# Splitting the last tile of the final neighbour sum into four column quarters, with per-quarter statistics

A Trainium2 kernel in raw Bass, reviewed for correctness before it was run.

## The reference

~~~python
import numpy as np
import jax
import jax.numpy as jnp
def _softmax(x, axis=-1):
    return jax.nn.softmax(x, axis=axis)
def _gelu(x):
    return jax.nn.gelu(x, approximate=True)
def _silu(x):
    return jax.nn.silu(x)
def _sigmoid(x):
    return jax.nn.sigmoid(x)
def _layernorm(x, axis=-1, eps=1e-05):
    m = jnp.mean(x, axis=axis, keepdims=True)
    v = jnp.var(x, axis=axis, keepdims=True)
    return (x - m) / jnp.sqrt(v + eps)
def _scatter_add(tgt, idx, src, axis=0):
    return tgt.at[idx].add(src)
def _segment_sum(src, seg, n):
    return jax.ops.segment_sum(src, seg, n)
kernel_name = 'mk_gnn_resnorm_d4_gnn_r8_872fdf'
def setup_inputs(seed: int=0):
    np.random.seed(seed)
    _w = jnp.asarray
    def _rec_inputs():
        import jax
        import jax.numpy as jnp
        _gk = jax.random.key(seed)
        x = -7.329e-05 + 0.9999 * jax.random.normal(jax.random.fold_in(_gk, 1), (1250, 1024), jnp.float32)
        _s = jax.random.randint(jax.random.fold_in(_gk, 2), (10000,), 0, 1250, jnp.int32)
        _d = jax.random.randint(jax.random.fold_in(_gk, 3), (10000,), 0, 1250, jnp.int32)
        _loop = jnp.arange(1250, dtype=jnp.int32)
        src = jnp.concatenate([_s, _d, _loop])
        dst = jnp.concatenate([_d, _s, _loop])
        _o = jnp.argsort(dst, stable=True)
        src = src[_o]
        dst = dst[_o]
        edge_weight = -0.000130211 + 0.031236 * jax.random.normal(jax.random.fold_in(_gk, 13), (21250,), jnp.float32)
        return (x, src, dst, edge_weight)
    x, src, dst, edge_weight = _rec_inputs()
    def _L0_gnn_setup():
        import jax, jax.numpy as jnp
        import numpy as np
        INDIM = 1024
        OUTDIM = 1024
        NNZ = 8192
        N = 6250
        key = jax.random.key(seed)
        k1, k2, k3, k4, k5 = jax.random.split(key, 5)
        x = jax.random.normal(k1, (N, INDIM), dtype=jnp.float32)
        stdv = np.sqrt(6.0 / (INDIM + OUTDIM))
        nnz_weight = jax.random.uniform(k2, (NNZ,), dtype=jnp.float32, minval=-stdv, maxval=stdv)
        bias = jax.random.normal(k3, (OUTDIM,), dtype=jnp.float32) * 0.02
        row = jax.random.randint(k4, (NNZ,), 0, OUTDIM, dtype=jnp.int64)
        col = jax.random.randint(k5, (NNZ,), 0, INDIM, dtype=jnp.int64)
        edge_index = jnp.stack([row, col])
        return {'x': x, 'nnz_weight': nnz_weight, 'bias': bias, 'edge_index': edge_index}
    _L0_gnn_all = _L0_gnn_setup()
    _L0_gnn_in = {k: v for k, v in _L0_gnn_all.items() if k in ('bias',)}
    del _L0_gnn_all
    def _L1_gnn_setup():
        import jax, jax.numpy as jnp
        import numpy as np
        N = 2500
        E = 40000
        IN = 1024
        HID = 256
        H = 4
        D = HID // H
        OUT = 1024
        EPS = 1e-06
        NEG_SLOPE = 0.2
        key = jax.random.key(seed)
        ks = jax.random.split(key, 8)
        x = jax.random.normal(ks[0], (N, IN), dtype=jnp.float32)
        edge_index = jax.random.randint(ks[1], (2, E), 0, N, dtype=jnp.int64)
        s = 0.02
        return {'x': x, 'edge_index': edge_index, 'rms_w': jnp.ones((IN,), dtype=jnp.float32), 'W_down': jax.random.normal(ks[2], (IN, HID), dtype=jnp.float32) * s, 'Wl': jax.random.normal(ks[3], (HID, HID), dtype=jnp.float32) * s, 'Wr': jax.random.normal(ks[4], (HID, HID), dtype=jnp.float32) * s, 'att': jax.random.normal(ks[5], (H, D), dtype=jnp.float32) * s, 'W_up': jax.random.normal(ks[6], (HID, OUT), dtype=jnp.float32) * s}
    _L1_gnn_all = _L1_gnn_setup()
    _L1_gnn_in = {k: v for k, v in _L1_gnn_all.items() if k in ('rms_w', 'W_down', 'Wl', 'Wr', 'att', 'W_up')}
    del _L1_gnn_all
    def _L2_gnn_setup():
        import jax, jax.numpy as jnp
        import numpy as np
        N_NODES = 1250
        N_EDGES = 20000
        DIM = 1024
        key = jax.random.key(seed)
        k1, k2, k3 = jax.random.split(key, 3)
        x = jax.random.normal(k1, (N_NODES, DIM), dtype=jnp.float32)
        edge_index = jax.random.randint(k2, (2, N_EDGES), 0, N_NODES, dtype=jnp.int64)
        W = jax.random.normal(k3, (DIM, DIM), dtype=jnp.float32) * (1.0 / np.sqrt(DIM))
        b = jnp.zeros((DIM,), dtype=jnp.float32)
        return {'x': x, 'edge_index': edge_index, 'W': W, 'b': b}
    _L2_gnn_all = _L2_gnn_setup()
    _L2_gnn_in = {k: v for k, v in _L2_gnn_all.items() if k in ('W', 'b')}
    del _L2_gnn_all
    def _L3_gnn_setup():
        import jax, jax.numpy as jnp
        import numpy as np
        N_NODES = 3125
        N_EDGES = 50000
        D = 1024
        def _sage_layer(h, edge_src, edge_dst, deg_inv, W_self, W_neigh, b):
            msg = h[edge_src]
            agg = jax.ops.segment_sum(msg, edge_dst, num_segments=h.shape[0])
            mean = agg * deg_inv[:, None]
            return h @ W_self + mean @ W_neigh + b
        key = jax.random.key(seed)
        ks = jax.random.split(key, 8)
        s = 1.0 / np.sqrt(D)
        return {'x': jax.random.normal(ks[0], (N_NODES, D), dtype=jnp.float32), 'edge_src': jax.random.randint(ks[1], (N_EDGES,), 0, N_NODES, dtype=jnp.int32), 'edge_dst': jax.random.randint(ks[2], (N_EDGES,), 0, N_NODES, dtype=jnp.int32), 'W_self0': jax.random.normal(ks[3], (D, D), dtype=jnp.float32) * s, 'W_neigh0': jax.random.normal(ks[4], (D, D), dtype=jnp.float32) * s, 'b0': jnp.zeros((D,), dtype=jnp.float32), 'W_self1': jax.random.normal(ks[5], (D, D), dtype=jnp.float32) * s, 'W_neigh1': jax.random.normal(ks[6], (D, D), dtype=jnp.float32) * s, 'b1': jnp.zeros((D,), dtype=jnp.float32)}
    _L3_gnn_all = _L3_gnn_setup()
    _L3_gnn_in = {k: v for k, v in _L3_gnn_all.items() if k in ('W_self0', 'W_neigh0', 'b0', 'W_self1', 'W_neigh1', 'b1')}
    del _L3_gnn_all
    return {'x': x, 'src': src, 'dst': dst, 'edge_weight': edge_weight, 'L0_gnn_bias': _L0_gnn_in['bias'], 'L1_gnn_rms_w': _L1_gnn_in['rms_w'], 'L1_gnn_W_down': _L1_gnn_in['W_down'], 'L1_gnn_Wl': _L1_gnn_in['Wl'], 'L1_gnn_Wr': _L1_gnn_in['Wr'], 'L1_gnn_att': _L1_gnn_in['att'], 'L1_gnn_W_up': _L1_gnn_in['W_up'], 'L2_gnn_W': _L2_gnn_in['W'], 'L2_gnn_b': _L2_gnn_in['b'], 'L3_gnn_W_self0': _L3_gnn_in['W_self0'], 'L3_gnn_W_neigh0': _L3_gnn_in['W_neigh0'], 'L3_gnn_b0': _L3_gnn_in['b0'], 'L3_gnn_W_self1': _L3_gnn_in['W_self1'], 'L3_gnn_W_neigh1': _L3_gnn_in['W_neigh1'], 'L3_gnn_b1': _L3_gnn_in['b1']}
def reference(x, src, dst, edge_weight, L0_gnn_bias, L1_gnn_rms_w, L1_gnn_W_down, L1_gnn_Wl, L1_gnn_Wr, L1_gnn_att, L1_gnn_W_up, L2_gnn_W, L2_gnn_b, L3_gnn_W_self0, L3_gnn_W_neigh0, L3_gnn_b0, L3_gnn_W_self1, L3_gnn_W_neigh1, L3_gnn_b1):
    import jax
    import jax.numpy as jnp
    def _L0_gnn_ref(x, nnz_weight, bias, edge_index):
        import jax, jax.numpy as jnp
        import numpy as np
        INDIM = 1024
        OUTDIM = 1024
        NNZ = 8192
        N = 6250
        row, col = (edge_index[0], edge_index[1])
        W = jnp.zeros((OUTDIM, INDIM), dtype=nnz_weight.dtype).at[row, col].add(nnz_weight)
        return x @ W.T + bias
    def _L1_gnn_ref(x, edge_index, rms_w, W_down, Wl, Wr, att, W_up):
        import jax, jax.numpy as jnp
        import numpy as np
        N = 2500
        E = 40000
        IN = 1024
        HID = 256
        H = 4
        D = HID // H
        OUT = 1024
        EPS = 1e-06
        NEG_SLOPE = 0.2
        n = x.shape[0]
        ms = jnp.mean(jnp.square(x), axis=-1, keepdims=True)
        x = x * jax.lax.rsqrt(ms + EPS) * rms_w
        x = x @ W_down
        loop = jnp.arange(n, dtype=edge_index.dtype)
        src = jnp.concatenate([edge_index[0], loop])
        dst = jnp.concatenate([edge_index[1], loop])
        xl = (x @ Wl).reshape(n, H, D)
        xr = (x @ Wr).reshape(n, H, D)
        msg = xl[src] + xr[dst]
        act = jnp.where(msg > 0, msg, NEG_SLOPE * msg)
        e = jnp.einsum('ehd,hd->eh', act, att)
        m = jax.ops.segment_max(e, dst, num_segments=n)
        p = jnp.exp(e - m[dst])
        denom = jax.ops.segment_sum(p, dst, num_segments=n)
        alpha = p / (denom[dst] + 1e-16)
        out = jax.ops.segment_sum(alpha[..., None] * xl[src], dst, num_segments=n)
        out = out.reshape(n, HID)
        return out @ W_up
    def _L2_gnn_ref(x, edge_index, W, b):
        import jax, jax.numpy as jnp
        import numpy as np
        N_NODES = 1250
        N_EDGES = 20000
        DIM = 1024
        n = x.shape[0]
        loops = jnp.arange(n, dtype=edge_index.dtype)
        src = jnp.concatenate([edge_index[0], loops])
        dst = jnp.concatenate([edge_index[1], loops])
        deg = jax.ops.segment_sum(jnp.ones_like(dst, dtype=x.dtype), dst, num_segments=n)
        dinv = jnp.where(deg > 0, jax.lax.rsqrt(deg), jnp.zeros_like(deg))
        norm = dinv[src] * dinv[dst]
        h = x @ W
        msg = h[src] * norm[:, None]
        out = jax.ops.segment_sum(msg, dst, num_segments=n) + b
        return jax.nn.relu(out)
    def _L3_gnn_ref(x, edge_src, edge_dst, W_self0, W_neigh0, b0, W_self1, W_neigh1, b1):
        import jax, jax.numpy as jnp
        import numpy as np
        N_NODES = 3125
        N_EDGES = 50000
        D = 1024
        def _sage_layer(h, edge_src, edge_dst, deg_inv, W_self, W_neigh, b):
            msg = h[edge_src]
            agg = jax.ops.segment_sum(msg, edge_dst, num_segments=h.shape[0])
            mean = agg * deg_inv[:, None]
            return h @ W_self + mean @ W_neigh + b
        N = x.shape[0]
        deg = jax.ops.segment_sum(jnp.ones_like(edge_dst, dtype=x.dtype), edge_dst, num_segments=N)
        deg_inv = 1.0 / jnp.maximum(deg, 1.0)
        h = jax.nn.relu(_sage_layer(x, edge_src, edge_dst, deg_inv, W_self0, W_neigh0, b0))
        out = _sage_layer(h, edge_src, edge_dst, deg_inv, W_self1, W_neigh1, b1)
        return out
    edge_index = jnp.stack([src, dst])
    x = _layernorm(x + _L0_gnn_ref(x, edge_weight, L0_gnn_bias, edge_index), axis=-1)
    x = _layernorm(x + _L1_gnn_ref(x, edge_index, L1_gnn_rms_w, L1_gnn_W_down, L1_gnn_Wl, L1_gnn_Wr, L1_gnn_att, L1_gnn_W_up), axis=-1)
    x = _layernorm(x + _L2_gnn_ref(x, edge_index, L2_gnn_W, L2_gnn_b), axis=-1)
    x = _layernorm(x + _L3_gnn_ref(x, src, dst, L3_gnn_W_self0, L3_gnn_W_neigh0, L3_gnn_b0, L3_gnn_W_self1, L3_gnn_W_neigh1, L3_gnn_b1), axis=-1)
    return x
_drawn_inputs = setup_inputs
def setup_inputs(seed=0):
    import zlib
    import numpy as np
    out = dict(_drawn_inputs(seed))
    spreads = {'L1_gnn_rms_w': (1.0, 0.6),
     'L2_gnn_b': (0.0, 0.1),
     'L3_gnn_b0': (0.0, 0.1),
     'L3_gnn_b1': (0.0, 0.1)}
    factors = {'L1_gnn_W_down': 3.25,
     'L1_gnn_Wl': 3.272,
     'L1_gnn_Wr': 8.0,
     'L1_gnn_att': 8.0,
     'L1_gnn_W_up': 3.268}
    for name, (base, spread) in spreads.items():
        noise = np.random.default_rng([zlib.crc32(name.encode()), seed]).standard_normal(out[name].shape)
        drawn = base * np.exp(spread * noise) if base else spread * noise
        out[name] = jnp.asarray(drawn.astype(out[name].dtype))
    for name, factor in factors.items():
        out[name] = (out[name] * factor).astype(out[name].dtype)
    return out
~~~

## The kernel before

This version passed the check below.

Parts that the change does not touch are left out, as marked.

~~~python
from contextlib import ExitStack
import concourse.bass as bass
from concourse import mybir
DT = mybir.dt
F32, F32R, I32 = DT.float32, DT.float32r, DT.int32
ALU = mybir.AluOpType
ACT = mybir.ActivationFunctionType
AX = mybir.AxisListType
P = 128
NODES, EDGES = 1250, 21250
FEAT, HID, HEADS = 1024, 256, 4
HEAD_DIM = HID // HEADS
BLOCKS = -(-NODES // P)
ROWS = BLOCKS * P
KB = FEAT // P
HALF = 512
PART = P // 2
QUAD = HALF // P
PAIR = 2 * P
SUB = 55
SUBS = -(-NODES // SUB)
SUB_TILES = 8
WINDOW = SUB_TILES * P
GROUP = 32
ROW_GROUPS = 6
FINE = 8
ROW_FINES = GROUP // FINE * ROW_GROUPS
ROW_EDGES = GROUP * ROW_GROUPS
ROUNDS = -(-P * ROW_EDGES // WINDOW)
EDGES_HELD = (ROUNDS + 1) * WINDOW + P * ROW_EDGES
CELL = 11
CELL_VIEW = 2 * P
CELL_COLS = CELL * BLOCKS
BATCH = 4
BATCHES = -(-NODES // (CELL * BATCH))
CELLS = BATCH * BATCHES
WEIGHT_BATCHES = -(-FEAT // (CELL * BATCH))
CLEARED_BY_POOL = WEIGHT_BATCHES // 2
CELL_ROUNDS = -(-P * ROW_EDGES // CELL_VIEW)
FIELDS = 3
KH = HID // P
QUADS = SUB_TILES // QUAD
FAR_EDGE = 32768.0
NO_NODE = 4 * ROWS
EPS = 1e-5
RMS_EPS = 1e-6
SLOPE = 0.2
BOUND = 40.0
BIG_ROOT = 2.0 ** 50
LINE = 16
class Memory:
    def __init__(self, nc, ctx, stage):
        self.nc, self.ctx, self.stage, self.named, self.gathered, self.gaps = nc, ctx, stage, [], [], 0
    def sb(self, name, shape, dtype=F32, side=None):
        return self.ctx.enter_context(self.nc.sbuf_tensor(f"{self.stage}_{name}", shape, dtype, side=side))
# ... lines 56 to 58 left out
    def ps(self, name, shape):
        return self.ctx.enter_context(self.nc.psum_tensor(f"{self.stage}_{name}", shape, F32))
    def sem(self, name):
        self.named.append(self.ctx.enter_context(self.nc.semaphore(f"{self.stage}_{name}")))
# ... lines 63 to 210 left out
def build_graph(nc, g, edge_fields, wt_d, w_hi, w_lo, xt_first, xt_d):
    COUNT_LAG = 1
# ... lines 213 to 217 left out
    with nc.Fori(0, rounds), ExitStack() as ctx:
# ... lines 219 to 280 left out
        def _(dve):
# ... lines 282 to 289 left out
            dve.drain()
            nc.vector.tensor_copy(part, fields[:, :, 1]).then_inc(part_made, 1)
            dve.wait_ge(fields_turned, 4)
            for n, held in enumerate((edge_key, edge_src)):
# ... lines 294 to 296 left out
            dve.drain()
            def mark(hot, held, b, width, ready):
                wide = [P, 2 * BATCH, width]
                nc.vector.tensor_tensor(
# ... lines 301 to 312 left out
            def add_counts(b):
# ... lines 314 to 316 left out
                nc.vector.tensor_tensor(held, count_ps[b % 2][:, :].rearrange("p (n a) -> p a n", a=BLOCKS),
                                        held.bitcast(F32), ALU.add).then_inc(added, 1)
            def add_weights(b):
                held = g["weights_held"][0:CELL_COLS, b, :]
                dve.wait_ge(cells_done, b + 1)
                nc.vector.tensor_tensor(held, weight_ps[b % 2][:, :], held, ALU.add).then_inc(weight_out, 1)
            def take_degrees(pair):
                dve.drain()
# ... lines 325 to 448 left out
class WeightSplit:
# ... lines 450 to 477 left out
    def wait(self, pe, k):
        pe.wait_ge(self.raw_free, k + 1)
def product(nc, out, hi, lo, split, width=FEAT):
    step = min(width, HALF)
    for k in range(split.blocks):
        split.wait(nc.tensor, k)
        for t, (x, w) in enumerate(((hi, split.hi), (hi, split.lo), (lo, split.hi))):
            for a in range(0, width, step):
# ... lines 486 to 489 left out
class Norm:
# ... lines 491 to 495 left out
    def root(self, act, nc, g, n):
        act.wait_ge(self.var_ready, n)
        nc.scalar.activation(self.rstd[:, :], self.mean_var[:, 1:2], ACT.Sqrt, bias=g["eps"][:, :])\
            .then_inc(self.std_ready, 1)
    def program(self, dve, nc, out, x, n):
        for h in range(2):
            nc.vector.bn_stats(self.stats[:, h, :], x[:, h * HALF:(h + 1) * HALF])
        dve.drain()
        nc.vector.bn_aggr(self.mean_var[:, :], self.stats[:, :, :]).then_inc(self.var_ready, 1)
        dve.wait_ge(self.std_ready, n)
        nc.vector.reciprocal(self.rstd[:, :], self.rstd[:, :])
# ... lines 507 to 509 left out
def front_stage(nc, g, io, w_hi, w_lo, xt_first, x1_d, xl_d, xr_d, loop_d, best, summed, first_src, first_got,
                dst_wide):
    EARLY, CLEAR = BLOCKS - 3, 4
    LAST_ROW, OWN_ROWS = (BLOCKS - 1) * P, 56
    with ExitStack() as ctx:
# ... lines 515 to 595 left out
        def _(sp):
# ... lines 597 to 611 left out
            def store_heads(tile):
# ... lines 613 to 616 left out
                for d, part in zip(xr_d, xr):
                    sp.dma_start(rows(d, tile), part[:, u, :].bitcast(F32)).then_inc(xr_stored[u], 16)
                sp.wait_ge(s["xr_whole"], tile + 1)
                if tile < BLOCKS - 1:
# ... lines 621 to 664 left out
            sp.wait_ge(s["last_scored"], 2 * 16 * (SUBS - LAST_ROW // SUB))
            sp.wait_ge(s["first_loaded"], 16 * (len(first_src) + 1))
            for u in range(2):
                sp.wait_ge(y_stored[u], 16 * (BLOCKS // 2))
        @block.gpsimd
        def _(pool):
# ... lines 671 to 673 left out
            pool.iota(sub_i[:, :], pattern=[[SUB, SUBS]], base=0, channel_multiplier=0).then_inc(s["counted_up"], 1)
            pool.wait_ge(s["first_loaded"], 16 * (len(first_src) + 1))
            messages_stored(pool, BLOCKS)
            gather_half(nc, first_got, first_src[0], 0, xl_d, g["first_landed"])
# ... lines 678 to 815 left out
        def _(dve):
# ... lines 817 to 827 left out
            def finish(tile):
# ... lines 829 to 834 left out
                dve.wait_ge(s["multiplied"], tile + 1)
                nc.vector.tensor_tensor(y[:, u, :], y_ps[:, :], x[:, u, :], ALU.add).then_inc(s["y_ps_free"], 1)
                dve.drain()
                norm.program(dve, nc, y[:, u, :], y[:, u, :], tile + 1).then_inc(s["normed"], 1)
            def scale_down(tile):
                u = tile % 2
# ... lines 841 to 977 left out
def attention_stage(nc, g, src_d, dst_d, xl_d, xr_d, best, summed, x1_d, mixed_d, fetched, first_src, first_got,
                    dst_wide):
    UNITS = QUADS * KH
    LAST = SUBS * UNITS
    RAWS = len(fetched.raw)
    FETCH_VISITS, SPLIT_VISITS = (4, 4, 5, 5, 6, 9, 12, 15, 18, 21), (5, 6, 8, 9, 11, 12, 14, 15, 17, 18)
    GOT = 7
    STORE_LAG, AHEAD_VISIT, AHEAD_NEEDS = 5, 17, -(-len(fetched.mixed) * P // SUB)
    rounds = nc.values_load(g["rounds"][0:1, 1:2], min_val=1, max_val=ROUNDS)
    with nc.Fori(0, rounds) as again, ExitStack() as ctx:
# ... lines 988 to 1038 left out
        AHEAD_LOADS = 16 * (len(fetched.x) + len(fetched.mixed))
        mixed_stored = m.sems("mixed_stored")
        block = m.block(gpsimd_works=True)
        def held(j, a):
            return got[(j * QUADS + a) % GOT]
        def gathered(j, a):
# ... lines 1045 to 1054 left out
        def _(sp):
            def load(j):
# ... lines 1057 to 1076 left out
                for part in range(2):
                    sp.dma_start(xr[j % 3][part * PART:part * PART + held, :].bitcast(F32),
                                 xr_d[part][j * SUB:j * SUB + held, :]).then_inc(xr_ready[j % 3], 16)
            def fetch(k):
                if k >= RAWS:
# ... lines 1082 to 1126 left out
            sp.wait_ge(nothing_stored, 16 * HEADS)
            sp.wait_ge(ahead_loaded, 16 * (len(fetched.x) + len(fetched.mixed)))
            for r in range(RAWS):
                sp.wait_ge(raw_ready[r], 16 * (len(fetched.rows) // RAWS))
            for s in range(2):
                sp.wait_ge(mixed_stored[s], 16 * ((SUBS + 1 - s) // 2))
# ... lines 1133 to 1321 left out
        def _(dve):
# ... lines 1323 to 1391 left out
            def low(n):
                k, columns = n // 2, slice(n % 2 * HALF, (n % 2 + 1) * HALF)
                dve.wait_ge(w_high_ready, n + 1)
                nc.vector.tensor_tensor(fetched.lo[k][:, columns], fetched.raw[k % RAWS][:, columns],
                                        fetched.hi[k][:, columns].bitcast(F32), ALU.subtract).then_inc(w_low_ready, 1)
            def finish_ahead():
                dve.wait_ge(ahead_loaded, AHEAD_LOADS)
# ... lines 1399 to 1405 left out
                dve.drain()
                nc.vector.bn_aggr(norm.mean_var[:, :], norm.stats[:, :, :]).then_inc(norm.var_ready, 1)
            def normalise_ahead():
                dve.wait_ge(norm.std_ready, 1)
                nc.vector.reciprocal(norm.rstd[:, :], norm.rstd[:, :])
                dve.drain()
# ... lines 1412 to 1452 left out
class Fetched:
    def __init__(self, m, io):
# ... lines 1455 to 1461 left out
        self.rows = [rows(io["L1_gnn_W_up"], k) for k in range(KH)] + [rows(io["L2_gnn_W"], k) for k in range(KB)]
        self.hi = [t[:, :] for t in self.up_hi + self.w_hi]
        self.lo = [t[:, :] for t in self.up_lo + self.w_lo]
GCN, GCN_SUM, SELF, NEIGH, HIDDEN_SUM, SELF_NEXT, NEIGH_NEXT, LAST_SUM = range(8)
def layers_stage(nc, g, io, mixed_d, x1_d, x2_d, x3_d, self_d, hidden_d, out_d, fetched):
    DENSE, SUMS, TURNED = (GCN, SELF, NEIGH, SELF_NEXT, NEIGH_NEXT), (GCN_SUM, HIDDEN_SUM, LAST_SUM), (SELF, SELF_NEXT)
    PHASES, LAST = 8, BLOCKS - 1
    MIXED_SLOTS, UP_SLOTS, UP_AHEAD, MIXED_AHEAD = len(fetched.mixed), 3, 2, 3
    SPLIT, RAWS = len(fetched.w_hi), len(fetched.raw)
    WEIGHTS = {SELF: io["L3_gnn_W_self0"], NEIGH: io["L3_gnn_W_neigh0"], SELF_NEXT: io["L3_gnn_W_self1"],
               NEIGH_NEXT: io["L3_gnn_W_neigh1"]}
    STORED = {GCN: x2_d, GCN_SUM: x3_d, SELF: self_d, HIDDEN_SUM: hidden_d, SELF_NEXT: self_d, LAST_SUM: out_d}
    NORMED = (GCN, GCN_SUM, LAST_SUM)
    BIASES = {GCN_SUM: io["L2_gnn_b"], SELF: io["L3_gnn_b0"], SELF_NEXT: io["L3_gnn_b1"]}
    EVEN, ODD = range(0, BLOCKS, 2), range(1, BLOCKS, 2)
    SIDE_LOADS = ([(GCN_SUM, 0), (SELF, 0)] + [(HIDDEN_SUM, t) for t in EVEN] + [(SELF_NEXT, 0)]
                  + [(LAST_SUM, t) for t in EVEN])
    REST_LOADS = ([(GCN_SUM, t) for t in range(BLOCKS)] + [(HIDDEN_SUM, t) for t in ODD]
                  + [(SELF_NEXT, t) for t in range(BLOCKS)] + [(LAST_SUM, t) for t in ODD])
    def unit(phase, t):
        return phase * BLOCKS + t
    def output(phase, t):
        return list(STORED).index(phase) * BLOCKS + t
    def turn_number(phase, t):
        return (0 if phase == GCN else 1 + TURNED.index(phase)) * BLOCKS + t
    def sum_number(phase, t):
        return SUMS.index(phase) * BLOCKS + t
    def raw_number(phase, k):
        return KB - SPLIT + list(WEIGHTS).index(phase) * KB + k if phase in WEIGHTS else k - SPLIT
    with ExitStack() as ctx:
        m = Memory(nc, ctx, "layers")
        parts_hi = m.sb("parts_hi", [P, BLOCKS - KH, FEAT], F32R)
        parts_lo = m.sb("parts_lo", [P, BLOCKS - KH, FEAT], F32R)
        hi = [parts_hi[:, t, :] for t in range(BLOCKS - KH)] + [t[:, :] for t in fetched.up_hi]
        lo = [parts_lo[:, t, :] for t in range(BLOCKS - KH)] + [t[:, :] for t in fetched.up_lo]
        w_hi = [t[:, :] for t in fetched.w_hi + [m.sb(f"w_hi{k}", [P, FEAT], F32R) for k in range(SPLIT, KB)]]
        w_lo = [t[:, :] for t in fetched.w_lo + [m.sb(f"w_lo{k}", [P, FEAT], F32R) for k in range(SPLIT, KB)]]
        raw = [t[:, :] for t in fetched.raw]
        x, mixed = fetched.x, fetched.mixed
        y = [m.sb(f"y{s}", [P, FEAT]) for s in range(2)]
        side = m.sb("side", [P, FEAT])
        rest = m.sb("rest", [P, FEAT])
        counts = [m.sb(f"counts{s}", [P, BLOCKS, P], F32R) for s in range(2)]
        mixed_hi = [m.sb(f"mixed_hi{s}", [P, KH, P], F32R) for s in range(2)]
        mixed_lo = [m.sb(f"mixed_lo{s}", [P, KH, P], F32R) for s in range(2)]
        norm = Norm(m)
        up_ps = m.ps("up_ps", [P, FEAT])
        turn_ps = m.ps("turn_ps", [P, KB * P])
        y_ps = [m.ps(f"y_ps{s}", [P, FEAT]) for s in range(2)]
        x_ready, counts_ready = m.sems("x_ready"), m.sems("counts_ready")
        mixed_ready, up_ready = m.sems("mixed_ready", MIXED_SLOTS), m.sems("up_ready", UP_SLOTS)
        raw_ready, y_stored = m.sems("raw_ready", RAWS), m.sems("y_stored")
        m.gathered = raw_ready + y_stored
        side_ready, side_free, rest_ready, rest_free, loop_added, half_summed, half_normed = (
            m.sem(n) for n in "side_ready side_free rest_ready rest_free loop_added half_summed half_normed".split())
        w_high_ready, w_low_ready, w_free, parts_free = (
            m.sem(n) for n in "w_high_ready w_low_ready w_free parts_free".split())
        mixed_turned, mixed_high, mixed_low, up_multiplied, up_free = (
            m.sem(n) for n in "mixed_turned mixed_high mixed_low up_multiplied up_free".split())
        turned, turned_high, turned_low, multiplied, dense_high, y_ps_free, y_ready = (
            m.sem(n) for n in "turned turned_high turned_low multiplied dense_high y_ps_free y_ready".split())
        def up_tile(t):
            return (x[0], x[1], rest)[t % UP_SLOTS][:, :]
        def mixed_turn(t):
            if t < MIXED_AHEAD:
                return y_ps[1][:, t % 2 * HALF:t % 2 * HALF + KH * P]
            return turn_ps[:, t % 2 * HALF:t % 2 * HALF + KH * P]
        def normed_up(t):
            return (x[0] if t == 0 else y[t % 2])[:, :]
        def stored(engine, phase, t):
            o = output(phase, t)
            engine.wait_ge(y_stored[o % 2], 16 * (o // 2 + 1))
        block = m.block(gpsimd_works=True)
        @block.sync
        def _(sp):
            def load_mixed(t):
                sp.wait_ge(mixed_turned, t - MIXED_SLOTS + 1)
                sp.dma_start(mixed[t % MIXED_SLOTS][:, :], rows(mixed_d, t)).then_inc(mixed_ready[t % MIXED_SLOTS], 16)
            def load_up(t):
                if t >= UP_SLOTS:
                    sp.wait_ge(up_free, t - UP_SLOTS + 1)
                if t == UP_SLOTS:
                    stored(sp, GCN, 0)
                    sp.wait_ge(turned, 1)
                sp.dma_start(up_tile(t), rows(x1_d, t)).then_inc(up_ready[t % UP_SLOTS], 16)
            def load_counts(phase, t):
                c = sum_number(phase, t)
                if c >= 2:
                    before = c - 2
                    sp.wait_ge(multiplied, unit(SUMS[before // BLOCKS], before % BLOCKS) + 1)
                sp.dma_start(counts[c % 2][:, :, :].rearrange("p b n -> p (b n)").bitcast(F32),
                             rows(g["counts_d"], t)).then_inc(counts_ready[c % 2], 16)
            def load_x(phase, t):
                n = turn_number(phase, t)
                if n - BLOCKS >= 2:
# ... lines 1557 to 1562 left out
            def load_bias(phase):
                before = SIDE_LOADS.index((phase, 0))
                if before:
                    sp.wait_ge(side_free, before)
                sp.dma_start(side[:, :], BIASES[phase].partition_broadcast(P)).then_inc(side_ready, 16)
            def load_rest(phase, t):
                before = REST_LOADS.index((phase, t))
                if before:
                    sp.wait_ge(rest_free, before)
                else:
                    sp.wait_ge(up_free, BLOCKS)
                source = GCN if phase == GCN_SUM else GCN_SUM
                stored(sp, source, t)
                sp.dma_start(rest[:, :], rows(STORED[source], t)).then_inc(rest_ready, 16)
            def load_self(phase, t):
                stored(sp, SELF if phase == HIDDEN_SUM else SELF_NEXT, t)
                if t % 2:
                    sp.wait_ge(rest_free, REST_LOADS.index((phase, t)))
                    sp.dma_start(rest[:, :], rows(self_d, t)).then_inc(rest_ready, 16)
                else:
                    sp.wait_ge(side_free, SIDE_LOADS.index((phase, t)))
                    sp.dma_start(side[:, :], rows(self_d, t)).then_inc(side_ready, 16)
            load_up(UP_SLOTS - 1)
            load_bias(GCN_SUM)
# ... lines 1587 to 1618 left out
        def _(pool):
# ... lines 1620 to 1649 left out
            for h in range(2):
                pool.wait_ge(half_normed, h + 1)
                pool.dma_start(rows(out_d, LAST)[:, h * HALF:(h + 1) * HALF], y[o % 2][:, h * HALF:(h + 1) * HALF])\
                    .then_inc(y_stored[o % 2], 16)
            for s in range(2):
                pool.wait_ge(y_stored[s], 16 * (len(STORED) * BLOCKS // 2 + (1 if s == o % 2 else 0)))
        @block.tensor
        def _(pe):
            def turn_mixed(t):
# ... lines 1659 to 1662 left out
                if t >= MIXED_AHEAD:
                    pe.wait_ge(turned_low, t - MIXED_AHEAD + 2)
                for k in range(KH):
                    last = nc.tensor.transpose(mixed_turn(t)[:, k * P:(k + 1) * P],
# ... lines 1667 to 1679 left out
            def turn(phase, t):
# ... lines 1681 to 1689 left out
                if n:
                    pe.wait_ge(turned_low, n)
                for k in range(KB):
                    last = nc.tensor.transpose(turn_ps[:, k * P:(k + 1) * P], rows_in[:, k * P:(k + 1) * P],
                                               g["ident"][:, :])
                last.then_inc(turned, 1)
            def multiply(phase, t, blocks):
                n = unit(phase, t)
                if blocks[0] == 0:
                    if phase == GCN or phase in TURNED:
                        pe.wait_ge(turned_low, turn_number(phase, t) + 1)
                    if n >= 2:
                        pe.wait_ge(y_ps_free, n - 1)
                for k in blocks:
                    if t == 0 and (phase != GCN or k >= SPLIT):
                        pe.wait_ge(w_low_ready, raw_number(phase, k) + 1)
                    for p, (rows_in, w) in enumerate(((hi, w_hi), (hi, w_lo), (lo, w_hi))):
                        for a in (0, HALF):
                            last = nc.tensor.matmul(y_ps[n % 2][:, a:a + HALF], rows_in[t][:, k * P:(k + 1) * P],
                                                    w[k][:, a:a + HALF], start=(k == 0 and p == 0),
                                                    stop=(k == KB - 1 and p == 2))
                    if phase in TURNED and t == LAST and k < KB - 1:
                        last.then_inc(w_free, 1)
                if blocks[-1] == KB - 1:
                    last.then_inc(multiplied, 1)
            def add_up(phase, t, tiles):
                n, c = unit(phase, t), sum_number(phase, t)
                if tiles[0] == 0:
                    if phase == GCN_SUM:
                        pe.wait_ge(loop_added, t + 1)
                    else:
                        pe.wait_ge(counts_ready[c % 2], 16 * (c // 2 + 1))
                    pe.wait_ge(y_ps_free, n - 1)
                for k in tiles:
                    if t == 0 and k == LAST:
                        pe.wait_ge(y_ps_free, n)
                    for part in (hi, lo):
                        for a in (0, HALF):
                            last = nc.tensor.matmul(y_ps[n % 2][:, a:a + HALF], counts[c % 2][:, k, :],
                                                    part[k][:, a:a + HALF], start=(k == 0 and part is hi),
                                                    stop=(k == LAST and part is lo))
                    if t == LAST and k == 0:
                        last.then_inc(parts_free, 1)
                if tiles[-1] == LAST:
                    last.then_inc(multiplied, 1)
            def add_up_last():
                n, c = unit(LAST_SUM, LAST), sum_number(LAST_SUM, LAST)
                pe.wait_ge(counts_ready[c % 2], 16 * (c // 2 + 1))
                pe.wait_ge(y_ps_free, n - 1)
                for a in (0, HALF):
                    for k in range(BLOCKS):
                        for part in (hi, lo):
                            last = nc.tensor.matmul(y_ps[n % 2][:, a:a + HALF], counts[c % 2][:, k, :],
                                                    part[k][:, a:a + HALF], start=(k == 0 and part is hi),
                                                    stop=(k == LAST and part is lo))
                    last.then_inc(half_summed, 1)
            def fill(n):
                for _ in range(n):
                    nc.tensor.matmul(y_ps[0][:, 0:HALF], fetched.up_hi[0][:, 0:P], fetched.up_lo[0][:, 0:HALF],
                                     start=True, stop=True)
            pe.sem_inc(mixed_turned, 1)
            pe.sem_inc(up_multiplied, 1)
            turn_mixed(1)
            turn(GCN, 0)
            turn_mixed(2)
            fill(4)
            multiply_up(1)
            for t in range(BLOCKS):
                multiply(GCN, t, range(KB // 2))
                if t + UP_AHEAD < BLOCKS:
                    multiply_up(t + UP_AHEAD)
                if t < LAST:
                    turn(GCN, t + 1)
                multiply(GCN, t, range(KB // 2, KB))
                if t + MIXED_AHEAD < BLOCKS:
                    turn_mixed(t + MIXED_AHEAD)
            for phase in range(1, PHASES):
                for t in range(BLOCKS):
                    if (phase, t) == (LAST_SUM, LAST):
                        add_up_last()
                    elif phase in SUMS:
                        add_up(phase, t, range(BLOCKS // 2))
                        if t == LAST and phase + 1 in TURNED:
                            turn(phase + 1, 0)
                        add_up(phase, t, range(BLOCKS // 2, BLOCKS))
                    else:
                        multiply(phase, t, range(KB // 2))
                        if phase in TURNED and t < LAST:
                            turn(phase, t + 1)
                        multiply(phase, t, range(KB // 2, KB))
        @block.scalar
        def _(act):
            load_table(nc, g, ACT.Sqrt)
            def weight_high(phase, k):
                r = raw_number(phase, k)
                if r >= RAWS:
                    act.wait_ge(raw_ready[r % RAWS], 16 * (r // RAWS))
                if phase in TURNED:
                    act.wait_ge(multiplied, unit(phase - 1, 0))
                elif phase != GCN and k < KB - 1:
                    act.wait_ge(w_free, TURNED.index(phase - 1) * (KB - 1) + k + 1)
                elif phase != GCN:
                    act.wait_ge(multiplied, unit(phase, 0))
                nc.scalar.activation(w_hi[k], raw[r % RAWS], ACT.Copy).then_inc(w_high_ready, 1)
            def take_mixed(t):
# ... lines 1795 to 1799 left out
            def take_turned(phase, t):
                act.wait_ge(turned, turn_number(phase, t) + 1)
                if phase == GCN and t >= BLOCKS - KH:
                    act.wait_ge(up_multiplied, BLOCKS)
                if phase in TURNED and t == 0:
                    act.wait_ge(parts_free, TURNED.index(phase) + 1)
                elif phase in TURNED:
                    act.wait_ge(multiplied, unit(phase, 0))
                nc.scalar.activation(hi[t], turn_ps[:, :], ACT.Copy).then_inc(turned_high, 1)
            def take_dense(phase, t):
                n = unit(phase, t)
                act.wait_ge(multiplied, n + 1)
                scale = g["root"][:, t:t + 1] if phase == GCN else 1.0
                nc.scalar.activation(hi[t], y_ps[n % 2][:, :], ACT.Copy, scale=scale).then_inc(dense_high, 1)
            act.sem_inc(mixed_high, 1)
            act.sem_inc(norm.std_ready, 1)
            take_mixed(1)
            take_turned(GCN, 0)
# ... lines 1818 to 1845 left out
        def _(dve):
# ... lines 1847 to 1856 left out
            def take_turned(phase, t):
                dve.wait_ge(turned_high, turn_number(phase, t) + 1)
                nc.vector.tensor_tensor(lo[t], turn_ps[:, :], hi[t].bitcast(F32), ALU.subtract).then_inc(turned_low, 1)
            def take_dense(phase, t):
                n = unit(phase, t)
                dve.wait_ge(dense_high, (DENSE.index(phase) // 2) * BLOCKS + t + 1)
                scale = g["root"][:, t:t + 1] if phase == GCN else 1.0
                nc.vector.scalar_tensor_tensor(out=lo[t], in0=y_ps[n % 2][:, :], scalar=scale, in1=hi[t].bitcast(F32),
                                               op0=ALU.mult, op1=ALU.subtract).then_inc(y_ps_free, 1)
            def add_loops(t):
                dve.wait_ge(counts_ready[t % 2], 16 * (t // 2 + 1))
                nc.vector.tensor_tensor(counts[t % 2][:, t, :], counts[t % 2][:, t, :].bitcast(F32), g["ident"][:, :],
                                        ALU.add).then_inc(loop_added, 1)
            def output_slot(phase, t):
                o = output(phase, t)
                if o >= 2:
                    dve.wait_ge(y_stored[o % 2], 16 * (o // 2))
                if 2 <= o < BLOCKS + 2:
                    dve.wait_ge(turned, o - 1)
                return y[o % 2][:, :]
            def normalise(phase, t, out):
                norm.program(dve, nc, out, out, NORMED.index(phase) * BLOCKS + t + 1).then_inc(y_ready, 1)
            def finish_up(t):
                out = output_slot(GCN, t)
                if t >= len(x):
                    dve.wait_ge(up_ready[t % UP_SLOTS], 16 * (t // UP_SLOTS + (1 if t % UP_SLOTS == len(x) else 0)))
                dve.wait_ge(up_multiplied, t + 1)
                nc.vector.tensor_tensor(out, up_ps[:, :], up_tile(t), ALU.add).then_inc(up_free, 1)
                dve.drain()
                normalise(GCN, t, out)
            def finish_gcn(t):
                n = unit(GCN_SUM, t)
                out = output_slot(GCN_SUM, t)
                dve.wait_ge(side_ready, 16 * (SIDE_LOADS.index((GCN_SUM, 0)) + 1))
                dve.wait_ge(rest_ready, 16 * (REST_LOADS.index((GCN_SUM, t)) + 1))
                dve.wait_ge(multiplied, n + 1)
                nc.vector.scalar_tensor_tensor(out=out, in0=y_ps[n % 2][:, :], scalar=g["root"][:, t:t + 1],
                                               in1=side[:, :], op0=ALU.mult, op1=ALU.add).then_inc(y_ps_free, 1)
                dve.drain()
                if t == LAST:
                    dve.sem_inc(side_free, 1)
                nc.vector.scalar_tensor_tensor(out=out, in0=out, scalar=0.0, in1=rest[:, :], op0=ALU.max,
                                               op1=ALU.add).then_inc(rest_free, 1)
                dve.drain()
                normalise(GCN_SUM, t, out)
            def finish_self(phase, t):
                n = unit(phase, t)
                out = output_slot(phase, t)
                dve.wait_ge(side_ready, 16 * (SIDE_LOADS.index((phase, 0)) + 1))
                dve.wait_ge(multiplied, n + 1)
                nc.vector.tensor_tensor(out, y_ps[n % 2][:, :], side[:, :], ALU.add).then_inc(y_ps_free, 1)
                dve.drain()
                if t == LAST:
                    dve.sem_inc(side_free, 1)
                if phase == SELF_NEXT:
                    dve.wait_ge(rest_ready, 16 * (REST_LOADS.index((phase, t)) + 1))
                    nc.vector.tensor_tensor(out, out, rest[:, :], ALU.add).then_inc(rest_free, 1)
                    dve.drain()
                dve.sem_inc(y_ready, 1)
            def finish_sum(phase, t):
                n = unit(phase, t)
                out = output_slot(phase, t)
                if t % 2:
                    dve.wait_ge(rest_ready, 16 * (REST_LOADS.index((phase, t)) + 1))
                    own = rest
                else:
                    dve.wait_ge(side_ready, 16 * (SIDE_LOADS.index((phase, t)) + 1))
                    own = side
                dve.wait_ge(multiplied, n + 1)
                nc.vector.scalar_tensor_tensor(out=out, in0=y_ps[n % 2][:, :], scalar=g["inverse"][:, t:t + 1],
                                               in1=own[:, :], op0=ALU.mult, op1=ALU.add).then_inc(y_ps_free, 1)
                dve.drain()
                dve.sem_inc(rest_free if t % 2 else side_free, 1)
                if phase == HIDDEN_SUM:
                    nc.vector.tensor_scalar(out, out, 0.0, None, ALU.max).then_inc(y_ready, 1)
                else:
                    normalise(phase, t, out)
            def finish_last():
                n, number = unit(LAST_SUM, LAST), len(NORMED) * BLOCKS
                out = output_slot(LAST_SUM, LAST)
                dve.wait_ge(rest_ready, 16 * (REST_LOADS.index((LAST_SUM, LAST)) + 1))
                for h in range(2):
                    columns = slice(h * HALF, (h + 1) * HALF)
                    dve.wait_ge(half_summed, h + 1)
                    nc.vector.scalar_tensor_tensor(out=out[:, columns], in0=y_ps[n % 2][:, columns],
                                                   scalar=g["inverse"][:, LAST:LAST + 1], in1=rest[:, columns],
                                                   op0=ALU.mult, op1=ALU.add)
                    dve.drain()
                    nc.vector.bn_stats(norm.stats[:, h, :], out[:, columns])
                dve.drain()
                nc.vector.bn_aggr(norm.mean_var[:, :], norm.stats[:, :, :]).then_inc(norm.var_ready, 1)
                dve.wait_ge(norm.std_ready, number)
                nc.vector.reciprocal(norm.rstd[:, :], norm.rstd[:, :])
                dve.drain()
                for h in range(2):
                    columns = slice(h * HALF, (h + 1) * HALF)
                    nc.vector.tensor_scalar(out[:, columns], out[:, columns], norm.mean_var[:, 0:1], norm.rstd[:, :],
                                            ALU.subtract, ALU.mult).then_inc(half_normed, 1)
            dve.sem_inc(mixed_low, 1)
            dve.sem_inc(up_free, 1)
            dve.sem_inc(norm.var_ready, 1)
            dve.sem_inc(y_ready, 1)
            take_mixed(1)
            take_turned(GCN, 0)
            take_mixed(2)
            weight_low(GCN, SPLIT)
            finish_up(1)
            for k in range(SPLIT + 1, KB):
                weight_low(GCN, k)
            for t in range(BLOCKS):
                if t < LAST:
                    take_turned(GCN, t + 1)
                if t + UP_AHEAD < BLOCKS:
                    finish_up(t + UP_AHEAD)
                else:
                    add_loops(t + UP_AHEAD - BLOCKS)
                take_dense(GCN, t)
                if t + MIXED_AHEAD < BLOCKS:
                    take_mixed(t + MIXED_AHEAD)
            for phase in range(1, PHASES):
                for t in range(BLOCKS):
                    if phase in SUMS and t == LAST and phase + 1 in TURNED:
                        take_turned(phase + 1, 0)
                    if phase == GCN_SUM:
                        finish_gcn(t)
                    if (phase, t) == (LAST_SUM, LAST):
                        finish_last()
                    elif phase in (HIDDEN_SUM, LAST_SUM):
                        finish_sum(phase, t)
                    if phase + 1 in TURNED and t < KB:
                        weight_low(phase + 1, t)
                    if phase == GCN_SUM and t + 2 < BLOCKS:
                        add_loops(t + 2)
                    if phase in TURNED and t < LAST:
                        take_turned(phase, t + 1)
                    if phase in TURNED and t == LAST:
                        for k in range(KB):
                            weight_low(phase + 1, k)
                    if phase in TURNED:
                        finish_self(phase, t)
                    if phase in (NEIGH, NEIGH_NEXT):
                        take_dense(phase, t)
def graph_layers(nc, io, out):
    def dram(name, shape):
        return nc.dram_tensor(name, shape, F32, kind="Internal").ap()
    x1_d, x2_d, x3_d = (dram(f"x{n}_d", [ROWS, FEAT]) for n in (1, 2, 3))
    self_d, hidden_d = dram("self_d", [ROWS, FEAT]), dram("hidden_d", [ROWS, FEAT])
    xl_d, mixed_d = dram("xl_d", [ROWS, HID]), dram("mixed_d", [ROWS, HID])
    xr_d = [dram(f"xr_{x}_d", [ROWS, HID]) for x in ("hi", "lo")]
    loop_d = dram("loop_d", [ROWS, HEADS])
    wt_d = dram("wt_d", [WEIGHT_BATCHES * BATCH * CELL, ROWS])
# ... lines 2008 to 2067 left out
def kernel(**inputs):
# ... lines 2069 to 2072 left out
    def pad(a, size, value):
        return np.concatenate([a, np.full(size - a.shape[0], value, a.dtype)])
    def columns(a):
        return np.ascontiguousarray(a.reshape(-1, P).T)
    dst_held = pad(edges["dst"], EDGES_HELD, NO_NODE)
# ... lines 2078 to 2096 left out
    io = {n: nc.dram_tensor(f"in_{n}", a.shape, mybir.dt.from_np(a.dtype), kind="ExternalInput").ap()
          for n, a in arrays.items()}
    out = nc.dram_tensor("out", (ROWS, FEAT), F32, kind="ExternalOutput").ap()
# ... lines 2100 to 2103 left out
~~~

## The change

The last output tile has nothing behind it to overlap with, so its addition, statistics and store form the kernel's tail. The change cuts the tile's sum into four 256-column quarters instead of two 512-column halves, each in its own PSUM bank. VectorE can then scale, add and take `bn_stats` of one quarter while TensorE sums the next. The two extra banks come from `turn_ps`, which is idle by then, and the four statistics go into a new `last_stats` buffer that one `bn_aggr` folds.

~~~diff
--- before.py
+++ after.py
@@ -1504,23 +1504,27 @@
         counts = [m.sb(f"counts{s}", [P, BLOCKS, P], F32R) for s in range(2)]
         mixed_hi = [m.sb(f"mixed_hi{s}", [P, KH, P], F32R) for s in range(2)]
         mixed_lo = [m.sb(f"mixed_lo{s}", [P, KH, P], F32R) for s in range(2)]
         norm = Norm(m)
+        last_stats = m.sb("last_stats", [P, FEAT // PAIR, 6])
         up_ps = m.ps("up_ps", [P, FEAT])
         turn_ps = m.ps("turn_ps", [P, KB * P])
         y_ps = [m.ps(f"y_ps{s}", [P, FEAT]) for s in range(2)]
         x_ready, counts_ready = m.sems("x_ready"), m.sems("counts_ready")
         mixed_ready, up_ready = m.sems("mixed_ready", MIXED_SLOTS), m.sems("up_ready", UP_SLOTS)
         raw_ready, y_stored = m.sems("raw_ready", RAWS), m.sems("y_stored")
         m.gathered = raw_ready + y_stored
-        side_ready, side_free, rest_ready, rest_free, loop_added, half_summed, half_normed = (
-            m.sem(n) for n in "side_ready side_free rest_ready rest_free loop_added half_summed half_normed".split())
+        side_ready, side_free, rest_ready, rest_free, loop_added, quarter_summed, half_normed = (
+            m.sem(n) for n in "side_ready side_free rest_ready rest_free loop_added quarter_summed half_normed".split())
         w_high_ready, w_low_ready, w_free, parts_free = (
             m.sem(n) for n in "w_high_ready w_low_ready w_free parts_free".split())
         mixed_turned, mixed_high, mixed_low, up_multiplied, up_free = (
             m.sem(n) for n in "mixed_turned mixed_high mixed_low up_multiplied up_free".split())
         turned, turned_high, turned_low, multiplied, dense_high, y_ps_free, y_ready = (
             m.sem(n) for n in "turned turned_high turned_low multiplied dense_high y_ps_free y_ready".split())
+        def quarter_of(a):
+            held = y_ps[unit(LAST_SUM, LAST) % 2] if a < HALF else turn_ps
+            return held[:, a % HALF * 2:a % HALF * 2 + PAIR]
         def up_tile(t):
             return (x[0], x[1], rest)[t % UP_SLOTS][:, :]
         def mixed_turn(t):
             if t < MIXED_AHEAD:
@@ -1733,17 +1737,18 @@
                 if tiles[-1] == LAST:
                     last.then_inc(multiplied, 1)
             def add_up_last():
                 n, c = unit(LAST_SUM, LAST), sum_number(LAST_SUM, LAST)
+                pe.wait_ge(turned_low, (1 + len(TURNED)) * BLOCKS)
                 pe.wait_ge(counts_ready[c % 2], 16 * (c // 2 + 1))
                 pe.wait_ge(y_ps_free, n - 1)
-                for a in (0, HALF):
+                for a in range(0, FEAT, PAIR):
                     for k in range(BLOCKS):
                         for part in (hi, lo):
-                            last = nc.tensor.matmul(y_ps[n % 2][:, a:a + HALF], counts[c % 2][:, k, :],
-                                                    part[k][:, a:a + HALF], start=(k == 0 and part is hi),
+                            last = nc.tensor.matmul(quarter_of(a), counts[c % 2][:, k, :],
+                                                    part[k][:, a:a + PAIR], start=(k == 0 and part is hi),
                                                     stop=(k == LAST and part is lo))
-                    last.then_inc(half_summed, 1)
+                    last.then_inc(quarter_summed, 1)
             def fill(n):
                 for _ in range(n):
                     nc.tensor.matmul(y_ps[0][:, 0:HALF], fetched.up_hi[0][:, 0:P], fetched.up_lo[0][:, 0:HALF],
                                      start=True, stop=True)
@@ -1931,21 +1936,21 @@
                     nc.vector.tensor_scalar(out, out, 0.0, None, ALU.max).then_inc(y_ready, 1)
                 else:
                     normalise(phase, t, out)
             def finish_last():
-                n, number = unit(LAST_SUM, LAST), len(NORMED) * BLOCKS
+                number = len(NORMED) * BLOCKS
                 out = output_slot(LAST_SUM, LAST)
                 dve.wait_ge(rest_ready, 16 * (REST_LOADS.index((LAST_SUM, LAST)) + 1))
-                for h in range(2):
-                    columns = slice(h * HALF, (h + 1) * HALF)
-                    dve.wait_ge(half_summed, h + 1)
-                    nc.vector.scalar_tensor_tensor(out=out[:, columns], in0=y_ps[n % 2][:, columns],
+                for q in range(FEAT // PAIR):
+                    columns = slice(q * PAIR, (q + 1) * PAIR)
+                    dve.wait_ge(quarter_summed, q + 1)
+                    nc.vector.scalar_tensor_tensor(out=out[:, columns], in0=quarter_of(q * PAIR),
                                                    scalar=g["inverse"][:, LAST:LAST + 1], in1=rest[:, columns],
                                                    op0=ALU.mult, op1=ALU.add)
                     dve.drain()
-                    nc.vector.bn_stats(norm.stats[:, h, :], out[:, columns])
-                dve.drain()
-                nc.vector.bn_aggr(norm.mean_var[:, :], norm.stats[:, :, :]).then_inc(norm.var_ready, 1)
+                    nc.vector.bn_stats(last_stats[:, q, :], out[:, columns])
+                dve.drain()
+                nc.vector.bn_aggr(norm.mean_var[:, :], last_stats[:, :, :]).then_inc(norm.var_ready, 1)
                 dve.wait_ge(norm.std_ready, number)
                 nc.vector.reciprocal(norm.rstd[:, :], norm.rstd[:, :])
                 dve.drain()
                 for h in range(2):
~~~

## The check

The check is the build for the chip, then a run in the instruction-level simulator with its race detector on. The run must end, and the outputs must be finite and agree with the reference within bounds. The ways it can end:

A. it passes
B. a data race: two accesses to the same memory (SBUF, PSUM or DRAM) that nothing orders, a PSUM bank conflict among them
C. a semaphore race: a wait that different increments can meet, or an increment or clear that is not ordered with a wait and can change what the wait sees
D. deadlock or hang: instructions wait on each other for ever, whether the build finds the cycle, the simulator stops, or the run times out
E. NaN or inf turns up in an output or on the way
F. wrong values: finite, but they differ from the reference by more than the check allows
G. a read of memory that was never written or still holds another tile's data, or an access out of bounds
H. the build refuses the kernel: no space, an operand or instruction that the hardware rules do not allow, or a check of the builder such as low-precision accumulation
I. the chip stops the program with an error

## The review, before the run

**Banks of the quarters.** `unit(LAST_SUM, LAST)` is 79, so `quarter_of` uses `y_ps[1]`. With `a % HALF * 2`, the four starts map as follows:
- 0 goes to `y_ps[1][:, 0:256]`.
- 256 goes to `y_ps[1][:, 512:768]`.
- 512 goes to `turn_ps[:, 0:256]`.
- 768 goes to `turn_ps[:, 512:768]`.

A bank holds 512 fp32, so these are four different banks and no slice crosses one. `up_ps`, `turn_ps` and two `y_ps` fill exactly eight banks. TensorE writing quarter q+1 therefore never shares a bank with VectorE reading quarter q. The Trainium skill's PSUM page makes `first_mm` clear a whole bank; only one group lives in each bank, so no partial sum loses its bits.

**Reuse of `turn_ps` (the new hazard).** The last earlier writer is `turn(SELF_NEXT, 9)`, on TensorE itself. The readers are ScalarE's and VectorE's `take_turned`. The added wait is `pe.wait_ge(turned_low, (1 + len(TURNED)) * BLOCKS)`, which is 30.

VectorE increments `turned_low` ten times for GCN (one before the loop, nine inside). SELF and SELF_NEXT each give ten: one at the preceding sum's last tile and nine in their own phase. The total is exactly 30, so the wait is reachable and covers the last reader. VectorE's read follows `dve.wait_ge(turned_high, ...)`, so ScalarE's read is covered through it. The mixed turns that use `turn_ps` belong to the GCN phase, long before. No cycle arises, because all 30 increments precede the LAST_SUM phase in VectorE's program.

**Reuse of `y_ps[1]`.** The previous tenant is unit 77. `pe.wait_ge(y_ps_free, n - 1)` waits for 78, and each of units 0 to 77 releases once. VectorE may still be reading unit 78 in `y_ps[0]`, which is in other banks.

**`quarter_summed`.** TensorE increments it after the last matmul of each quarter, four times in order. VectorE waits for 1, 2, 3, 4. One engine increments and one waits. It replaces `half_summed` one for one, so the semaphore count stays the same. `half_normed` is untouched: two increments against GpSimd's `h + 1`.

**Accumulation.** Each quarter runs ten tiles times `hi` and `lo`. It starts at `k == 0 and part is hi` and stops at `k == LAST and part is lo`. The moving slice `part[k][:, a:a + PAIR]` and the output are both 256 wide. Counts, weights and summation order per column are unchanged.

**VectorE tail.** `in0`, `in1` and `out` are all [128, 256], with one PSUM input. A drain separates the write of `out[:, columns]` from `bn_stats`. The next quarter touches other columns. All four rows of `last_stats` are written and drained before `bn_aggr`. `var_ready` is still incremented once and `number` is still 30. Removing `n` from `finish_last` leaves no use of it in the visible remainder.

**Numerics.** Four equal groups of 256 fold to the same mean and variance as two of 512, up to rounding.

**`last_stats`.** It is 4 × 6 fp32, or 96 bytes per partition, allocated after every other SBUF tensor in this stage, so it moves nothing. `norm.stats` still serves the ordinary tiles.

**Least trusted place: SBUF room.** The visible large tensors are parts 64 KiB, weights 64, up weights 16, `y` 8, `side` and `rest` 8, counts 10 and mixed halves 4. Adding two `x` tiles (8), about five raw rows (20) and about three mixed slots (3) gives roughly 205 KiB. The skill's SBUF page gives about 208 KiB usable. The constants in `g` must also fit, and their full list is not visible. An extra 96 bytes very probably fits, but no visible line proves it.

Chances: A 91%, B 2%, C 1%, D 1%, E 0.5%, F 1%, G 0.5%, H 2.5%, I 0.5%.

Forecast: A

## The result

The version passed the check. It also gave the right result on a Trainium2 chip.

## An earlier try

An earlier version of this change failed with a data race:

~~~text
PsumBankConflict: PSUM bank conflict (core 0): DVE READ(layers_y_ps1) and the earlier PE WRITE(layers_y_ps1) both use PSUM bank 6, partitions 0-31, and nothing orders them: the earlier instruction is PE instruction #6375 and engine DVE is only synchronized with PE instructions through #6355. Two engines may not access one 2048-byte PSUM bank within the same 32-partition quadrant at the same time, reads included and whether or not their bytes overlap (here partitions 0-127 on PE and 0-127 on DVE): the bank is one single-ported RAM per partition and the hardware does not arbitrate. On trn2 the NEFF runs to completion and NRT reports TRAINIUM_NC_ERROR_TYPE_PSUM_COLLISION (NRT_EXEC_COMPLETED_WITH_ERR, code 1004), a colliding read can return corrupted data and a colliding Activation or DVE write is mostly dropped; measured for every pairing of a PE write, an Activation read or write and a DVE read or write in one block, clean across quadrants and across banks. Order the two with a semaphore wait, or put them on different banks. (neuron-cc's scheduler fences such pairs, in a pass concourse does not run; Tile serializes the accesses to each PSUM bank.)
[cut]
~~~

From that version to this one:

~~~diff
--- before.py
+++ after.py
@@ -1515,18 +1515,21 @@
         m.gathered = raw_ready + y_stored
         side_ready, side_free, rest_ready, rest_free, loop_added, quarter_summed, half_normed = (
             m.sem(n) for n in "side_ready side_free rest_ready rest_free loop_added quarter_summed half_normed".split())
         w_high_ready, w_low_ready, w_free, parts_free = (
             m.sem(n) for n in "w_high_ready w_low_ready w_free parts_free".split())
         mixed_turned, mixed_high, mixed_low, up_multiplied, up_free = (
             m.sem(n) for n in "mixed_turned mixed_high mixed_low up_multiplied up_free".split())
         turned, turned_high, turned_low, multiplied, dense_high, y_ps_free, y_ready = (
             m.sem(n) for n in "turned turned_high turned_low multiplied dense_high y_ps_free y_ready".split())
+        def quarter_of(a):
+            held = y_ps[unit(LAST_SUM, LAST) % 2] if a < HALF else turn_ps
+            return held[:, a % HALF * 2:a % HALF * 2 + PAIR]
         def up_tile(t):
             return (x[0], x[1], rest)[t % UP_SLOTS][:, :]
         def mixed_turn(t):
             if t < MIXED_AHEAD:
                 return y_ps[1][:, t % 2 * HALF:t % 2 * HALF + KH * P]
             return turn_ps[:, t % 2 * HALF:t % 2 * HALF + KH * P]
         def normed_up(t):
             return (x[0] if t == 0 else y[t % 2])[:, :]
         def stored(engine, phase, t):
@@ -1729,28 +1732,27 @@
                             last = nc.tensor.matmul(y_ps[n % 2][:, a:a + HALF], counts[c % 2][:, k, :],
                                                     part[k][:, a:a + HALF], start=(k == 0 and part is hi),
                                                     stop=(k == LAST and part is lo))
                     if t == LAST and k == 0:
                         last.then_inc(parts_free, 1)
                 if tiles[-1] == LAST:
                     last.then_inc(multiplied, 1)
             def add_up_last():
                 n, c = unit(LAST_SUM, LAST), sum_number(LAST_SUM, LAST)
+                pe.wait_ge(turned_low, (1 + len(TURNED)) * BLOCKS)
                 pe.wait_ge(counts_ready[c % 2], 16 * (c // 2 + 1))
                 pe.wait_ge(y_ps_free, n - 1)
                 for a in range(0, FEAT, PAIR):
                     for k in range(BLOCKS):
                         for part in (hi, lo):
-                            last = nc.tensor.matmul(y_ps[n % 2][:, a:a + PAIR], counts[c % 2][:, k, :],
-                                                    part[k][:, a:a + PAIR],
-                                                    start=(a % HALF == 0 and k == 0 and part is hi),
-                                                    stop=(a % HALF > 0 and k == LAST and part is lo),
-                                                    skip_group_check=True)
+                            last = nc.tensor.matmul(quarter_of(a), counts[c % 2][:, k, :],
+                                                    part[k][:, a:a + PAIR], start=(k == 0 and part is hi),
+                                                    stop=(k == LAST and part is lo))
                     last.then_inc(quarter_summed, 1)
             def fill(n):
                 for _ in range(n):
                     nc.tensor.matmul(y_ps[0][:, 0:HALF], fetched.up_hi[0][:, 0:P], fetched.up_lo[0][:, 0:HALF],
                                      start=True, stop=True)
             pe.sem_inc(mixed_turned, 1)
             pe.sem_inc(up_multiplied, 1)
             turn_mixed(1)
             turn(GCN, 0)
@@ -1929,25 +1931,25 @@
                 nc.vector.scalar_tensor_tensor(out=out, in0=y_ps[n % 2][:, :], scalar=g["inverse"][:, t:t + 1],
                                                in1=own[:, :], op0=ALU.mult, op1=ALU.add).then_inc(y_ps_free, 1)
                 dve.drain()
                 dve.sem_inc(rest_free if t % 2 else side_free, 1)
                 if phase == HIDDEN_SUM:
                     nc.vector.tensor_scalar(out, out, 0.0, None, ALU.max).then_inc(y_ready, 1)
                 else:
                     normalise(phase, t, out)
             def finish_last():
-                n, number = unit(LAST_SUM, LAST), len(NORMED) * BLOCKS
+                number = len(NORMED) * BLOCKS
                 out = output_slot(LAST_SUM, LAST)
                 dve.wait_ge(rest_ready, 16 * (REST_LOADS.index((LAST_SUM, LAST)) + 1))
                 for q in range(FEAT // PAIR):
                     columns = slice(q * PAIR, (q + 1) * PAIR)
                     dve.wait_ge(quarter_summed, q + 1)
-                    nc.vector.scalar_tensor_tensor(out=out[:, columns], in0=y_ps[n % 2][:, columns],
+                    nc.vector.scalar_tensor_tensor(out=out[:, columns], in0=quarter_of(q * PAIR),
                                                    scalar=g["inverse"][:, LAST:LAST + 1], in1=rest[:, columns],
                                                    op0=ALU.mult, op1=ALU.add)
                     dve.drain()
                     nc.vector.bn_stats(last_stats[:, q, :], out[:, columns])
                 dve.drain()
                 nc.vector.bn_aggr(norm.mean_var[:, :], last_stats[:, :, :]).then_inc(norm.var_ready, 1)
                 dve.wait_ge(norm.std_ready, number)
                 nc.vector.reciprocal(norm.rstd[:, :], norm.rstd[:, :])
                 dve.drain()
~~~

## Why

The riskiest point is that TensorE sums one quarter while VectorE reads the one before it. `dve.wait_ge(quarter_summed, q + 1)` orders VectorE after quarter q only. Quarter q + 1 is unordered against that read by design, so the two must not share a bank.

`quarter_of` sees to this. `unit(LAST_SUM, LAST)` is 7 × 10 + 9 = 79, so `held` is `y_ps[1]` for starts 0 and 256, and `turn_ps` for 512 and 768. The offset `a % HALF * 2` is 0, 512, 0, 512. A bank holds 512 fp32 columns, so the four quarters start four different banks and each fills half of one.

The earlier try shows what happens otherwise. It wrote `y_ps[n % 2][:, a:a + PAIR]`, which puts columns 0 to 255 and 256 to 511 in one bank. The checker named bank 6. Given the order of allocation (`up_ps`, `turn_ps`, `y_ps`), that is the first half of `y_ps[1]`.

VectorE was synchronised through PE instruction #6355, and the conflicting write was #6375. The gap is 20, which is ten tiles times `hi` and `lo`, one quarter. This fits VectorE reading quarter 0 while TensorE wrote quarter 1. The bytes were disjoint, but the message says that overlap of bytes does not matter. Dropping the `* 2` in `quarter_of` would restore the shared bank (not run).

Separate banks also simplify accumulation. The earlier try kept `start` to the first quarter of each bank. Now every quarter sets it at `k == 0 and part is hi`. The Trainium skill's PSUM page says the first matmul of a group clears the written-bits of its whole bank. Here each bank holds one group, so no group is disturbed.

Borrowing `turn_ps` creates a reuse to order. In each turn ScalarE reads it and raises `turned_high`. VectorE waits for that, reads it too and raises `turned_low`. There are ten raises each for `GCN`, `SELF` and `SELF_NEXT`, so `pe.wait_ge(turned_low, (1 + len(TURNED)) * BLOCKS)` asks for exactly 30. A value of 31 would have hung (not run).

TensorE had already met this bound. `multiply(SELF_NEXT, 9, ...)` runs `pe.wait_ge(turned_low, turn_number(phase, t) + 1)`, which is 29 + 1 = 30. The new wait therefore documents the reuse and adds no ordering. By this reading, leaving it out would not have broken the kernel (not run).

For `y_ps[1]` the previous holder is unit 77. `pe.wait_ge(y_ps_free, n - 1)` waits for 78, and units 0 to 77 release once each. Unit 78 may still be read, but it is in `y_ps[0]`, in other banks.

In the statistics, each quarter's `out[:, columns]` is drained before `bn_stats`. All four rows of `last_stats` are written before the drain and `bn_aggr`. The groups have equal size, and the passing comparison bears out the combined mean and variance. `var_ready` still rises once, so `number` stays 30.

The extra 96 bytes per partition fitted, as the build passed. The evidence does not settle how much SBUF was left, nor whether the tail became shorter.

## On a chip

The Trainium skill's PSUM page says that the chip does not arbitrate a bank shared by two engines, and that colliding reads can be wrong even without an error near the edge of the overlap. A collision also needs both accesses in the same cycle, so a run with right values is weaker proof of separation than the bank arithmetic in `quarter_of`. Here the chip run also gave the right result. Its timing is not shown.

## The review in hindsight

The forecast was right. The deciding step was working out the four slices and concluding "these are four different banks and no slice crosses one" in effect, then "TensorE writing quarter q+1 therefore never shares a bank with VectorE reading quarter q". That is the exact property the earlier try lacked.

There is one omission. The review says, rightly, that the new `turned_low` wait covers the last reader of `turn_ps`. It did not notice that TensorE had already waited for 30 in `multiply(SELF_NEXT, 9, ...)`, through `turn_number(phase, t) + 1`. The conclusion stands, but the wait is redundant.

SBUF room was named as the least trusted place. That was fair, because the full list of constants is left out, and the build then closed it.

## What to carry to other kernels

When a PSUM result is split so that one engine drains a piece while TensorE writes the next, count banks and not columns: two pieces on the same partitions in flight at once need different banks, or a wait between the two. A piece smaller than a bank still occupies the whole bank, on every 32-partition quadrant it touches, for this purpose. When a borrowed PSUM buffer supplies the extra banks, count the releases of its last readers against the wait.
